# Ordering the tensor engine's first gate/up matmuls against the scalar engine's evacuation of the weight-remainder PSUM banks where the prologue meets the first tile

A Trainium2 kernel in raw Bass, reviewed for correctness before it was run.

## The reference

~~~python
import numpy as np
import jax
import jax.numpy as jnp
def _softmax(x, axis=-1):
    return jax.nn.softmax(x, axis=axis)
def _gelu(x):
    return jax.nn.gelu(x, approximate=True)
def _silu(x):
    return jax.nn.silu(x)
def _sigmoid(x):
    return jax.nn.sigmoid(x)
def _layernorm(x, axis=-1, eps=1e-05):
    m = jnp.mean(x, axis=axis, keepdims=True)
    v = jnp.var(x, axis=axis, keepdims=True)
    return (x - m) / jnp.sqrt(v + eps)
def _scatter_add(tgt, idx, src, axis=0):
    return tgt.at[idx].add(src)
def _segment_sum(src, seg, n):
    return jax.ops.segment_sum(src, seg, n)
kernel_name = 'mk_xattn_ffn_d1_seqx_r2_65e051'
def setup_inputs(seed: int=0):
    np.random.seed(seed)
    _w = jnp.asarray
    def _rec_inputs():
        import jax
        import jax.numpy as jnp
        _rk = jax.random.key(seed)
        x = -0.000125 + 0.9999 * jax.random.normal(jax.random.fold_in(_rk, 1), (32, 256, 512), jnp.float32)
        _lenS = 256 - jax.random.randint(jax.random.fold_in(_rk, 7), (32,), 0, max(1, 256 // 4) + 1, jnp.int32)
        _lenS2 = 256 - jax.random.randint(jax.random.fold_in(_rk, 8), (32,), 0, max(1, 256 // 4) + 1, jnp.int32)
        _ctx_1024P = jax.random.normal(jax.random.fold_in(_rk, 11), (32, 16, 512), jnp.float32)
        _ctx_1024c = jax.random.dirichlet(jax.random.fold_in(_rk, 511), 0.3 * jnp.ones((16,), jnp.float32), (32, 256))
        _ctx_1024t = jnp.einsum('bsk,bkd->bsd', _ctx_1024c, _ctx_1024P)
        _ctx_1024t = _ctx_1024t * jax.lax.rsqrt(jnp.mean(jnp.square(_ctx_1024t)) + 1e-12) * 0.953939
        ctx_1024 = -1.52775e-05 + 0.999936 * (_ctx_1024t + 0.3 * jax.random.normal(jax.random.fold_in(_rk, 611), (32, 256, 512), jnp.float32))
        return (x, ctx_1024)
    x, ctx_1024 = _rec_inputs()
    def _L0_xattn_setup():
        import jax, jax.numpy as jnp
        import numpy as np
        G = 8
        SCALE = 0.125
        RESID = 1.0
        EPS = 1e-05
        key = jax.random.key(seed)
        ks = jax.random.split(key, 9)
        B, C, D = (64, 256, 512)
        s = 0.02
        return {'inp_q': jax.random.normal(ks[0], (B, C, D), jnp.float32), 'inp_k': jax.random.normal(ks[1], (B, C, D), jnp.float32), 'inp_v': jax.random.normal(ks[2], (B, C, D), jnp.float32), 'Wt': jax.random.normal(ks[3], (C, C), jnp.float32) * s, 'Wp': jax.random.normal(ks[4], (C, C), jnp.float32) * s, 'Wg': jax.random.normal(ks[5], (C, C), jnp.float32) * s, 'Wz': jax.random.normal(ks[6], (G, C // G, C // G), jnp.float32) * s, 'gamma': jax.random.normal(ks[7], (C,), jnp.float32), 'beta': jax.random.normal(ks[8], (C,), jnp.float32)}
    _L0_xattn_all = _L0_xattn_setup()
    _L0_xattn_in = {k: v for k, v in _L0_xattn_all.items() if k in ('Wt', 'Wp', 'Wg', 'Wz', 'gamma', 'beta')}
    del _L0_xattn_all
    def _L0_ffn_setup():
        import jax, jax.numpy as jnp
        import numpy as np
        BLOCK = 16
        _GRID = jnp.array([0.0, 0.5, 1.0, 1.5, 2.0, 3.0, 4.0, 6.0], dtype=jnp.float32)
        _MID = jnp.array([0.25, 0.75, 1.25, 1.75, 2.5, 3.5, 5.0], dtype=jnp.float32)
        def fp4_quant_dequant(x):
            shape = x.shape
            xb = x.reshape(shape[:-1] + (shape[-1] // BLOCK, BLOCK))
            scale = jnp.max(jnp.abs(xb), axis=-1, keepdims=True) / 6.0
            scale = jnp.maximum(scale, jnp.float32(1e-12))
            xn = xb / scale
            idx = jnp.searchsorted(_MID, jnp.abs(xn))
            q = _GRID[idx] * jnp.sign(xn) * scale
            return q.reshape(shape)
        def fp4_linear(x, w):
            xq = fp4_quant_dequant(x)
            wq = fp4_quant_dequant(w)
            return jnp.einsum('bsk,nk->bsn', xq, wq)
        key = jax.random.key(seed)
        k1, k2, k3, k4 = jax.random.split(key, 4)
        H, I = (512, 1408)
        x = jax.random.normal(k1, (4, 2048, H), dtype=jnp.float32)
        w_gate = jax.random.normal(k2, (I, H), dtype=jnp.float32) * 0.02
        w_up = jax.random.normal(k3, (I, H), dtype=jnp.float32) * 0.02
        w_down = jax.random.normal(k4, (H, I), dtype=jnp.float32) * 0.02
        return {'x': x, 'w_gate': w_gate, 'w_up': w_up, 'w_down': w_down}
    _L0_ffn_all = _L0_ffn_setup()
    _L0_ffn_in = {k: v for k, v in _L0_ffn_all.items() if k in ('w_gate', 'w_up', 'w_down')}
    del _L0_ffn_all
    return {'x': x, 'ctx_1024': ctx_1024, 'L0_xattn_Wt': _L0_xattn_in['Wt'], 'L0_xattn_Wp': _L0_xattn_in['Wp'], 'L0_xattn_Wg': _L0_xattn_in['Wg'], 'L0_xattn_Wz': _L0_xattn_in['Wz'], 'L0_xattn_gamma': _L0_xattn_in['gamma'], 'L0_xattn_beta': _L0_xattn_in['beta'], 'L0_ffn_w_gate': _L0_ffn_in['w_gate'], 'L0_ffn_w_up': _L0_ffn_in['w_up'], 'L0_ffn_w_down': _L0_ffn_in['w_down']}
def reference(x, ctx_1024, L0_xattn_Wt, L0_xattn_Wp, L0_xattn_Wg, L0_xattn_Wz, L0_xattn_gamma, L0_xattn_beta, L0_ffn_w_gate, L0_ffn_w_up, L0_ffn_w_down):
    import jax
    import jax.numpy as jnp
    def _L0_xattn_ref(inp_q, inp_k, inp_v, Wt, Wp, Wg, Wz, gamma, beta):
        import jax, jax.numpy as jnp
        import numpy as np
        G = 8
        SCALE = 0.125
        RESID = 1.0
        EPS = 1e-05
        b, C, d = inp_v.shape
        cg = C // G
        t = jnp.einsum('oc,bcd->bod', Wt, inp_v)
        p = jnp.einsum('oc,bcd->bod', Wp, inp_q)
        g = jnp.einsum('oc,bcd->bod', Wg, inp_k)
        tg = t.reshape(b, G, cg, d)
        pg = p.reshape(b, G, cg, d)
        gg = g.reshape(b, G, cg, d)
        att = jnp.einsum('bgcd,bgcd->bg', pg, gg) * SCALE
        x = att[:, :, None, None] * tg
        x = jnp.einsum('goc,bgcd->bgod', Wz, x)
        mean = x.mean(axis=(2, 3), keepdims=True)
        var = x.var(axis=(2, 3), keepdims=True)
        xn = (x - mean) / jnp.sqrt(var + EPS)
        xn = xn.reshape(b, C, d) * gamma[None, :, None] + beta[None, :, None]
        return xn + inp_v * RESID
    def _L0_ffn_ref(x, w_gate, w_up, w_down):
        import jax, jax.numpy as jnp
        import numpy as np
        BLOCK = 16
        _GRID = jnp.array([0.0, 0.5, 1.0, 1.5, 2.0, 3.0, 4.0, 6.0], dtype=jnp.float32)
        _MID = jnp.array([0.25, 0.75, 1.25, 1.75, 2.5, 3.5, 5.0], dtype=jnp.float32)
        def fp4_quant_dequant(x):
            shape = x.shape
            xb = x.reshape(shape[:-1] + (shape[-1] // BLOCK, BLOCK))
            scale = jnp.max(jnp.abs(xb), axis=-1, keepdims=True) / 6.0
            scale = jnp.maximum(scale, jnp.float32(1e-12))
            xn = xb / scale
            idx = jnp.searchsorted(_MID, jnp.abs(xn))
            q = _GRID[idx] * jnp.sign(xn) * scale
            return q.reshape(shape)
        def fp4_linear(x, w):
            xq = fp4_quant_dequant(x)
            wq = fp4_quant_dequant(w)
            return jnp.einsum('bsk,nk->bsn', xq, wq)
        gate = fp4_linear(x, w_gate)
        y = fp4_linear(x, w_up)
        h = jax.nn.silu(gate) * y
        return fp4_linear(h, w_down)
    x = x + _L0_xattn_ref(_layernorm(x, axis=-1), ctx_1024, ctx_1024, L0_xattn_Wt, L0_xattn_Wp, L0_xattn_Wg, L0_xattn_Wz, L0_xattn_gamma, L0_xattn_beta)
    x = x + _L0_ffn_ref(_layernorm(x, axis=-1), L0_ffn_w_gate, L0_ffn_w_up, L0_ffn_w_down)
    return x
_drawn_inputs = setup_inputs
def setup_inputs(seed=0):
    import zlib
    import numpy as np
    out = dict(_drawn_inputs(seed))
    spreads = {}
    factors = {}
    for name, (base, spread) in spreads.items():
        noise = np.random.default_rng([zlib.crc32(name.encode()), seed]).standard_normal(out[name].shape)
        drawn = base * np.exp(spread * noise) if base else spread * noise
        out[name] = jnp.asarray(drawn.astype(out[name].dtype))
    for name, factor in factors.items():
        out[name] = (out[name] * factor).astype(out[name].dtype)
    return out
~~~

## The kernel before

This version failed with a data race:

~~~text
PsumBankConflict: PSUM bank conflict (core 0): Activation READ(pairs) and the earlier PE WRITE(pairs) both use PSUM bank 2, partitions 0-31, and nothing orders them: the earlier instruction is PE instruction #350 and engine Activation is only synchronized with PE instructions through #331. Two engines may not access one 2048-byte PSUM bank within the same 32-partition quadrant at the same time, reads included and whether or not their bytes overlap (here partitions 0-127 on PE and 0-127 on Activation): the bank is one single-ported RAM per partition and the hardware does not arbitrate. On trn2 the NEFF runs to completion and NRT reports TRAINIUM_NC_ERROR_TYPE_PSUM_COLLISION (NRT_EXEC_COMPLETED_WITH_ERR, code 1004), a colliding read can return corrupted data and a colliding Activation or DVE write is mostly dropped; measured for every pairing of a PE write, an Activation read or write and a DVE read or write in one block, clean across quadrants and across banks. Order the two with a semaphore wait, or put them on different banks. (neuron-cc's scheduler fences such pairs, in a pass concourse does not run; Tile serializes the accesses to each PSUM bank.)
Prior Instruction I-632 :  PE Matmult wait:S[x_lo_done]>=1 out=[dt.float32@pairs_set+1024:[[2048, 128], [1, 352]]] in=[dt.float16@w_gate_hi_set:[[5632, 128], [1, 352]], dt.float16@xT0_hi_set:[[512, 128], [1, 128]]] start_tensor_calc=True stop_tensor_calc=False tile_size=(128, 128) tile_position=(0, 0) 
[cut]
~~~

Parts that the change does not touch are left out, as marked.

~~~python
from contextlib import ExitStack
import concourse.bass as bass
from concourse import mybir
P = 128
F32 = mybir.dt.float32
F16 = mybir.dt.float16
F32R = mybir.dt.float32r
U32 = mybir.dt.uint32
ALU = mybir.AluOpType
ACT = mybir.ActivationFunctionType
AX_X = mybir.AxisListType.X
RMAX = bass.bass_isa.ReduceOp.max
BLK = 16
EPS = 1e-5
SCALE = 0.125
SIXTH = 1.0 / 6.0
TINY = 1e-12
EXPONENT = 0x7F800000
SNAP = 1.5 * 2.0 ** 22
SNAP_BELOW = 1.0 - 2.0 ** -22
XS = 2.0 ** 8
QS = 2.0 ** 10
# ... lines 23 to 29 left out
def build(nc, x, ctx_in, Wt, Wp, Wg, Wz, gamma, beta, w_gate, w_up, w_down, out):
    NB, C, D = x.shape
    H = w_gate.shape[0]
    G = Wz.shape[0]
    CG = C // G
    HT = C // P
    NT = NB * HT
    KD = D // P
    KH = H // P
    GROUPS = 4
    GW = H // GROUPS
    XB, HB = D // BLK, H // BLK
    SETS = [(0, 4), (4, 4), (8, 3)]
    assert HT == 2 and KD == 4 and KH == 11 and GW <= 512 and GW % BLK == 0 and CG == 32
    WCOLS = KD * H
    WCH = WCOLS // H
    HALF = WCOLS // 2
    PARTS = ((0, 0), (0, 1), (1, 0))
    with ExitStack() as stack:
        def sb(name, shape, dt=F32):
            return stack.enter_context(nc.sbuf_tensor(name, shape, dt))
        def psum(name, shape, dt=F32):
            return stack.enter_context(nc.psum_tensor(name, shape, dt))
        def sem(name):
            return stack.enter_context(nc.semaphore(name))
# ... lines 55 to 148 left out
        w_rest_done = sem("w_rest_done")
        w_lo_done = sem("w_lo_done")
        x_loaded = sem("x_loaded")
        c_loaded = sem("c_loaded")
# ... lines 153 to 232 left out
            if m < 2:
                for r in range(KH):
                    cols = [r * D + k * P for k in range(KD)]
                    weight_sets.append((m, cols, (cols[-1] + P - 1) // H,
                                        [w1[m][part][:, :, r * P:(r + 1) * P] for part in range(2)]))
            else:
                for r in range(KD):
                    for k0, nk in SETS:
                        cols = [r * H + (k0 + k) * P for k in range(nk)]
                        weight_sets.append((m, cols, r,
                                            [w2[part][:, k0:k0 + nk, r * P:(r + 1) * P] for part in range(2)]))
        sets_of_half = sum(1 for m, cols, *_ in weight_sets if m * WCOLS + cols[0] < HALF)
        def staged_half(f):
            return up_staged[:, (f - 2) * HALF:(f - 1) * HALF] if f in (2, 3) else raw[:, (0, 1, 0, 0, 2, 0)[f], :]
        def staged(m, col, width):
            return staged_half(2 * m + col // HALF)[:, col % HALF:col % HALF + width]
        def sets_of_chunk(n):
            return [(k, m, cols, dst) for k, (m, cols, chunk, dst) in enumerate(weight_sets) if WCH * m + chunk == n]
        PHASES = 3 * WCH + 1
        FINAL = sets_of_chunk(3 * WCH - 1)
        assert len(FINAL) == 3
        def rest_bank(k):
            return obank if k >= FINAL[0][0] else pairs[:, 1, k % 2, :]
        block = stack.enter_context(nc.Block())
        @block.sync
        def _(sp):
            def load_x(b):
                at_least(sp, q_norm, HT * b)
                at_least(sp, xc_ready, HT * b)
                sp.dma_start(x_in[:], x_dram[b]).then_inc(x_loaded, 16)
            def load_ctx(b):
                at_least(sp, c_ready, HT * b)
                at_least(sp, xc_ready, HT * b)
                sp.dma_start(c_in[:], c_dram[b]).then_inc(c_loaded, 16)
            def load_raw(f):
                m, n = divmod(f, 2)
                dst = staged_half(f)
                if m == 2:
                    sp.dma_start(dst.rearrange("p (r k) -> p r k", k=H),
                                 raw_dram[m][:, 2 * n:2 * n + 2, :]).then_inc(raw_loaded[f], 16)
                else:
                    r, rest = divmod(HALF, D)
                    whole = dst[:, 0:r * D] if n == 0 else dst[:, rest:]
                    part = dst[:, r * D:] if n == 0 else dst[:, 0:rest]
                    sp.dma_start(whole.rearrange("p (r k) -> p r k", k=D),
                                 raw_dram[m][:, n * (r + 1):n * (r + 1) + r, :]).then_inc(raw_loaded[f], 16)
                    sp.dma_start(part, raw_dram[m][:, r, n * rest:(n + 1) * rest]).then_inc(raw_loaded[f], 16)
            def store(j, s):
                sp.wait_ge(o_ready, j + 1)
                sp.dma_start(o_dram[j], o_sb[:, s, :]).then_inc(o_written[s], 16)
            load_x(0)
            for f in range(2):
                load_raw(f)
            for f in range(2, 5):
                load_raw(f)
            load_x(1)
            load_ctx(1)
            sp.wait_ge(w_rest_done, sets_of_half)
            load_raw(5)
            def body(i):
                ahead = not isinstance(i, int) or i + 2 < NB
                for s in range(HT):
                    j = HT * i + s
                    if ahead and s == 0:
                        load_x(i + 2)
                    if ahead and s == 1:
                        load_ctx(i + 2)
                    if not isinstance(j, int) or j > 0:
                        store(j - 1, 1 - s)
            body(0)
            with sp.Fori(1, NB - 2) as i:
                body(i)
            body(NB - 2)
            body(NB - 1)
            store(NT - 1, 1)
            for s in range(2):
                sp.wait_ge(o_written[s], 16 * (NT // 2))
        @block.tensor
        def _(pe):
            def scores(t, s, pair):
                pe.wait_ge(q_ready, (t - s) + HT)
                for n, (wT, src, done) in enumerate(((wpT, q_parts, p_done), (wgT, c_parts, g_done),
                                                     (wuT, c_parts, u_done))):
                    if n == 1:
                        pe.wait_ge(c_ready, (t - s) + HT)
                    if n == 2:
                        at_least(pe, u_copied, t)
                        at_least(pe, w_ready, t)
                    dst = ubank[:, :] if n == 2 else pairs[:, pair, n, :]
                    for k in range(HT):
                        for wpart, part in PARTS:
                            mm = pe.matmul(dst, wT[wpart][:, k, s * P:(s + 1) * P], src[part][:, k, :],
                                           start=(k == 0 and wpart == 0 and part == 0), stop=(k == HT - 1 and wpart == 1))
                    mm.then_inc(done, 1)
            def group_means(t):
                pe.wait_ge(u_copied, t + 1)
                pe.wait_ge(pg_summed, t + 1)
                pe.wait_ge(rowst_ready, t + 1)
                pe.matmul(ubank[:, 0:3], gmean[:, :], rowst[:, :], start=True, stop=True).then_inc(grp_done, 1)
            def group_spread(t):
                pe.wait_ge(sq_steps, 2 * t + 2)
                pe.wait_ge(grp_copied, t + 1)
                pe.matmul(ubank[:, 4:5], gmean[:, :], att[:, 1:2], start=True, stop=True).then_inc(spread_done, 1)
            def turn_x(t, bank):
                pe.wait_ge(xq_ready, t + 1)
                for k in range(KD):
                    mm = pe.transpose(bank[:, k * P:(k + 1) * P], xq[:, k * P:(k + 1) * P], ident[:, :])
                mm.then_inc(x_turned, 1)
            def turn_h(j, r):
                pe.wait_ge(hq_ready, 3 * j + r + 1)
                k0, nk = SETS[r]
                for k in range(nk):
                    mm = pe.transpose(tbank[:, (r + 1) % 2, k, :], hq[:, (k0 + k) * P:(k0 + k + 1) * P], ident[:, :])
                mm.then_inc(h_turned, 1)
            def hidden(j, s, c):
                pair = (s + 1 + c) % 2
                for k in range(KD):
                    for part, wpart in PARTS:
                        for n in range(2):
                            mm = pe.matmul(pairs[:, pair, n, 0:GW], xT[s][part][:, k, :],
                                           w1[n][wpart][:, k, c * GW:(c + 1) * GW],
                                           start=(k == 0 and part == 0 and wpart == 0), stop=(k == KD - 1 and part == 1))
                mm.then_inc(gu_done, 1)
            def output(j):
                at_least(pe, o_ready, j)
                for r, (k0, nk) in enumerate(SETS):
                    pe.wait_ge(h_lo_done, 3 * j + r + 1)
                    for k in range(k0, k0 + nk):
                        for part, wpart in PARTS:
                            mm = pe.matmul(obank[:, :], hT[part][:, k, :], w2[wpart][:, k, :],
                                           start=(k == 0 and part == 0 and wpart == 0), stop=(k == KH - 1 and part == 1))
                mm.then_inc(o_done, 1)
            def turn_weights(weight_set):
                k, m, cols, _ = weight_set
                pe.wait_ge(w_q_done, WCH * m + weight_sets[k][2] + 1)
                at_least(pe, w_hi_done, k - 1)
                for c, col in enumerate(cols):
                    mm = pe.transpose(tbank[:, k % 2, c, :], staged(m, col, P), ident[:, :])
                mm.then_inc(w_turned, 1)
            def turn_weights_again(weight_set):
                k, m, cols, _ = weight_set
                at_least(pe, w_lo_done, k if weight_set in FINAL else k - 1)
                for c, col in enumerate(cols):
                    pe.matmul(rest_bank(k)[:, c * P:(c + 1) * P], staged(m, col, P), ident[:, :],
                              start=(c == 0), stop=False)
            def rest_of_weights(weight_set):
                k, _, cols, dst = weight_set
                pe.wait_ge(w_hi_done, k + 1)
                pe.matmul(rest_bank(k)[:, 0:len(cols) * P].rearrange("p (c n) -> p c n", n=P), minus_ident[:, :], dst[0],
                          start=False, stop=True).then_inc(w_rest_done, 1)
            pe.wait_ge(ident_made, 2)
            pe.wait_ge(attw_loaded, 48)
            for n in range(2):
                for k in range(HT):
                    for s in range(HT):
                        mm = pe.transpose(tbank[:, n, k * HT + s, :], w_nat[:, 1 + n, s, k * P:(k + 1) * P], ident[:, :])
                mm.then_inc(attw_in_psum, 1)
            pe.wait_ge(diag_loaded, 16 * G)
            for s in range(HT):
                mm = pe.transpose(obank[:, s * P:(s + 1) * P], wz_bd[:, s, :], ident[:, :])
            mm.then_inc(attw_in_psum, 1)
            pe.wait_ge(attw_copied, 3)
            pe.wait_ge(attw_split, 1)
            for k in range(HT):
                for s in range(HT):
                    mm = pe.matmul(tbank[:, 0, k * HT + s, :], w_nat[:, 0, s, k * P:(k + 1) * P], wzT[:, s, :],
                                   start=True, stop=True)
            mm.then_inc(attw_in_psum, 1)
            pe.wait_ge(attw_split, 3)
            pe.wait_ge(consts_made, 1)
            pe.wait_ge(minus_made, 1)
            for n in range(PHASES):
                sets = sets_of_chunk(n - 2)
                for one, before in zip(sets + [None], [None] + sets):
                    if one:
                        turn_weights(one)
                    if before:
                        rest_of_weights(before)
                    if one:
                        turn_weights_again(one)
                t, step = divmod(n - 1, 6)
                if step == 0 and 0 <= t < HT:
                    at_least(pe, pg_summed, t)
                    scores(t, t, 0)
                    group_means(t)
                if step == 1 and t < HT:
                    group_spread(t)
                if n == 7:
                    turn_x(0, obank)
            def body(i):
                more = not isinstance(i, int) or i + 1 < NB
                for s in range(HT):
                    j = HT * i + s
                    first = isinstance(j, int) and j == 0
                    if more:
                        at_least(pe, h_done, GROUPS * (j - 1) + 3)
                        if first:
                            pe.wait_ge(pg_summed, 2)
                        scores(j + 2, s, s)
                    pe.wait_ge(x_lo_done, j + 1)
                    for c in range(GROUPS):
                        if c == 1 and more:
                            pe.wait_ge(pg_summed, j + 3)
                        else:
                            at_least(pe, h_done, GROUPS * j + (c - 1 if c else 0))
                        hidden(j, s, c)
                        if first:
                            a, b, last = FINAL
                            for step, one in (((turn_weights, a), (turn_weights, b), (turn_weights_again, a)),
                                              ((rest_of_weights, a),),
                                              ((turn_weights, last), (turn_weights_again, b), (rest_of_weights, b)),
                                              ((turn_weights_again, last), (rest_of_weights, last)))[c]:
                                step(one)
                        if c > 0 and not first:
                            if c != 2:
                                at_least(pe, h_lo_done, 3 * (j - 1) + (c - 2 if c == 3 else 0))
                            turn_h(j - 1, c - 1)
                        if c == 1 and more:
                            group_means(j + 2)
                        if c == 2 and more:
                            group_spread(j + 2)
                    if not first:
                        output(j - 1)
                    if more or s == 0:
                        if first:
                            pe.wait_ge(w_lo_done, len(weight_sets))
                        at_least(pe, h_lo_done, 3 * (j - 1) + 2)
                        turn_x(j + 1, tbank[:, 0].rearrange("p k n -> p (k n)"))
            body(0)
            with pe.Fori(1, NB - 2) as i:
                body(i)
            body(NB - 2)
            body(NB - 1)
            for r in range(3):
                pe.wait_ge(h_lo_done, 3 * (NT - 1) + max(r - 1, 0))
                turn_h(NT - 1, r)
            output(NT - 1)
        @block.scalar
        def _(act):
            def copy_p(t, pair):
                act.wait_ge(p_done, t + 1)
                at_least(act, pg_summed, t)
                nc.scalar.copy(p_sb[:, :], pairs[:, pair, 0, :]).then_inc(p_copied, 1)
            def copy_u(t):
                act.wait_ge(u_done, t + 1)
                at_least(act, u_stats, t)
                at_least(act, v_ready, t)
                nc.scalar.copy(u_sb[:, :], ubank[:, :]).then_inc(u_copied, 1)
            def affine(t):
                act.wait_ge(aff_steps, 8 * t + 8)
                at_least(act, x1_ready, t)
                nc.scalar.activation(v_sb[:, :], u_sb[:, :], ACT.Identity, bias=att[:, 10:11],
                                     scale=att[:, 8:9]).then_inc(v_ready, 1)
            def split_hi(dst, bank, n, turned, count, done):
                act.wait_ge(turned, count)
                nc.scalar.copy(dst, tbank[:, bank, 0:n, :]).then_inc(done, 1)
            def ctx_hi(b):
                act.wait_ge(c_loaded, 16 * b + 16)
                at_least(act, u_done, HT * b)
                nc.scalar.copy(c_parts[0][:, :, :], c_in[:, :, :]).then_inc(c_hi_done, 1)
            def q_hi(b):
                act.wait_ge(q_norm, HT * b + HT)
                at_least(act, p_done, HT * b)
                nc.scalar.copy(q_parts[0][:, :, :], q[:, :, :]).then_inc(q_hi_done, 1)
            def snap(buf, exp_done, count, done):
                act.wait_ge(exp_done, count)
                nc.scalar.activation(buf, buf, ACT.Relu, bias=snap_minus[:, :], scale=SNAP).then_inc(done, 1)
            def weights_hi(weight_set):
                k, _, cols, dst = weight_set
                split_hi(dst[0], k % 2, len(cols), w_turned, k + 1, w_hi_done)
            def weights_lo(weight_set):
                k, _, cols, dst = weight_set
                act.wait_ge(w_rest_done, k + 1)
                nc.scalar.copy(dst[1], rest_bank(k)[:, 0:len(cols) * P].rearrange("p (c n) -> p c n",
                                                                                 n=P)).then_inc(w_lo_done, 1)
            for n, w in enumerate((Wt, Wp, Wg)):
                act.dma_start(w_nat[:, n], w.rearrange("(h p) c -> p h c", p=P)).then_inc(attw_loaded, 16)
            act.dma_start(c_in[:], c_dram[0]).then_inc(c_loaded, 16)
            act.wait_ge(diag_zeroed, 1)
            for g in range(G):
                r = (g % (P // CG)) * CG
                act.dma_start(wz_bd[r:r + CG, g // (P // CG), r:r + CG], Wz[g]).then_inc(diag_loaded, 16)
            with nc.allow_non_contiguous_dma("512 numbers"):
                for n, w in enumerate((gamma, beta)):
                    act.dma_start(gb[:, n, :], w.rearrange("(h p) -> p h", p=P)).then_inc(vectors_loaded, 16)
            act.wait_ge(ident_made, 2)
            nc.scalar.activation(minus_ident[:, :], ident[:, :], ACT.Identity, scale=-1.0).then_inc(minus_made, 1)
            for n, (dst, src) in enumerate(((wpT[0], tbank[:, 0]), (wgT[0], tbank[:, 1]), (wzT, obank), (wuT[0], tbank[:, 0]))):
                act.wait_ge(attw_in_psum, n + 1)
                nc.scalar.copy(dst[:, :, :].rearrange("p a b -> p (a b)"),
                               obank[:, 0:HT * P] if n == 2 else src.rearrange("p a b -> p (a b)")).then_inc(attw_copied, 1)
                if n == 1:
                    ctx_hi(0)
            q_hi(0)
            act.wait_ge(consts_made, 1)
            for n in range(PHASES):
                if n < 3 * WCH:
                    snap(wm[n % 2], w_exp_done, n + 1, w_snap_done)
                sets = sets_of_chunk(n - 2)
                for one, before in zip(sets + [None], [None] + sets):
                    if one:
                        weights_hi(one)
                    if before:
                        weights_lo(before)
                t, step = divmod(n - 1, 6)
                if 0 <= t < HT:
                    if step == 0:
                        copy_p(t, 0)
                        copy_u(t)
                    if step == 2:
                        affine(t)
                if n == 5:
                    snap(xm[:, :], x_exp_done, 1, x_snap_done)
                if n == 7:
                    act.wait_ge(x_turned, 1)
                    nc.scalar.copy(xT[0][0][:, :, :].rearrange("p k n -> p (k n)"), obank[:, :]).then_inc(x_hi_done, 1)
                    ctx_hi(1)
                if n == 9:
                    q_hi(1)
            def body(i):
                ahead = not isinstance(i, int) or i + 2 < NB
                more = not isinstance(i, int) or i + 1 < NB
                for s in range(HT):
                    j = HT * i + s
                    first = isinstance(j, int) and j == 0
                    if more:
                        copy_p(j + 2, s)
                    if not first:
                        snap(hm[:, :], h_exp_done, j, h_snap_done)
                    if more:
                        copy_u(j + 2)
                    if ahead and s == 1:
                        ctx_hi(i + 2)
                    for c in range(GROUPS):
                        act.wait_ge(gu_done, GROUPS * j + c + 1)
                        at_least(act, h_done, GROUPS * j + c - 1)
                        if first and c == 0:
                            act.wait_ge(w_q_done, 3 * WCH)
                        nc.scalar.activation(silu[:, c % 2, :], pairs[:, (s + 1 + c) % 2, 0, 0:GW], ACT.Silu,
                                             scale=w_unit[:, 0:1]).then_inc(silu_done, 1)
                        if first:
                            for one in (FINAL[0:2], (), FINAL[2:], ())[c]:
                                weights_hi(one)
                            for one in ((), FINAL[0:1], FINAL[1:2], FINAL[2:])[c]:
                                weights_lo(one)
                        if c == 0 and ahead and s == 1:
                            q_hi(i + 2)
                        if c > 0 and not first:
                            k0, nk = SETS[c - 1]
                            split_hi(hT[0][:, k0:k0 + nk, :], c % 2, nk, h_turned, 3 * (j - 1) + c, h_hi_done)
                        if c == 2 and (more or s == 0):
                            snap(xm[:, :], x_exp_done, j + 2, x_snap_done)
                        if c == 2 and more:
                            affine(j + 2)
                    if more or s == 0:
                        split_hi(xT[1 - s][0][:, :, :], 0, KD, x_turned, j + 2, x_hi_done)
            body(0)
            with act.Fori(1, NB - 2) as i:
                body(i)
            body(NB - 2)
            body(NB - 1)
            snap(hm[:, :], h_exp_done, NT, h_snap_done)
            for r, (k0, nk) in enumerate(SETS):
                split_hi(hT[0][:, k0:k0 + nk, :], (r + 1) % 2, nk, h_turned, 3 * (NT - 1) + r + 1, h_hi_done)
        @block.vector
        def _(dve):
            def to_y(y, src, rinv, done):
                nc.vector.scalar_tensor_tensor(out=blocks(y), in0=blocks(src), scalar=SNAP_BELOW, in1=over_block(rinv),
                                               op0=ALU.mult, op1=ALU.mult).then_inc(done, 1)
            def power(m, y, done):
                nc.vector.tensor_scalar(m.bitcast(U32), y.bitcast(U32), EXPONENT, None, ALU.bitwise_and).then_inc(done, 1)
            def snap_add(y, m, done):
                nc.vector.scalar_tensor_tensor(out=y, in0=m, scalar=SNAP, in1=y, op0=ALU.add, op1=ALU.add).then_inc(done, 1)
            def snap_back(y, m, done):
                nc.vector.scalar_tensor_tensor(out=y, in0=m, scalar=SNAP, in1=y, op0=ALU.add,
                                               op1=ALU.subtract).then_inc(done, 1)
            def to_q(q_out, y, scale, factor, done):
                nc.vector.scalar_tensor_tensor(out=blocks(q_out), in0=blocks(y), scalar=-factor, in1=over_block(scale),
                                               op0=ALU.mult, op1=ALU.mult).then_inc(done, 1)
            def block_max(dst, src, done):
                nc.vector.tensor_reduce(dst, blocks(src), AX_X, ALU.max, apply_absolute_value=True).then_inc(done, 1)
            def fp4_scale(dst, amax, done):
                nc.vector.tensor_scalar(dst, amax, SIXTH, TINY, ALU.mult, ALU.max).then_inc(done, 1)
            def split_lo(dst, hi, bank, n, hi_done, count, done):
                dve.wait_ge(hi_done, count)
                nc.vector.tensor_tensor(dst, tbank[:, bank, 0:n, :], hi, ALU.subtract).then_inc(done, 1)
            def ln1(b):
                dve.wait_ge(x_loaded, 16 * b + 16)
                for s in range(HT):
                    nc.vector.bn_stats(ln1_st[:, s, :], x_in[:, s, :]).then_inc(ln1_stats, 16 // HT)
                for s in range(HT):
                    wait_apart(dve, vectors_loaded, ln1_stats, 16 * b + 16)
                    nc.vector.bn_aggr(ln1_mv[:, s, :], ln1_st[:, s, :]).then_inc(ln1_mean, 1)
            def normalise1(b):
                dve.wait_ge(ln1_rstd, b + 1)
                at_least(dve, q_ready, HT * b)
                for s in range(HT):
                    nc.vector.tensor_scalar(q[:, s, :], x_in[:, s, :], ln1_mv[:, s, 0:1], ln1_rs[:, s, 1:2],
                                            ALU.subtract, ALU.mult).then_inc(q_norm, 1)
            def sum_pg(t, pair):
                at_least(dve, grp_done, t)
# ... lines 634 to 834 left out
            def body(i):
                more = not isinstance(i, int) or i + 1 < NB
                ahead = not isinstance(i, int) or i + 2 < NB
                for s in range(HT):
                    j = HT * i + s
                    t = j + 2
                    first = isinstance(j, int) and j == 0
                    quant_x = more or s == 0
                    if more:
                        sum_pg(t, s)
                    if not first:
                        h_snap_add(j - 1)
                    if more:
                        u_moments(t)
                    if not first:
                        h_snap_back(j - 1)
                    if more:
                        u_mean(t)
                    if not first:
                        h_finish(j - 1)
                    for c in range(GROUPS):
                        if c == 3 and quant_x:
                            x_finish(j + 1)
                        gated(j, s, c)
                        if c > 0 and not first:
                            k0, nk = SETS[c - 1]
                            split_lo(hT[1][:, k0:k0 + nk, :], hT[0][:, k0:k0 + nk, :], c % 2, nk, h_hi_done,
# ... lines 862 to 890 left out
                    if quant_x:
                        split_lo(xT[1 - s][1][:, :, :], xT[1 - s][0][:, :, :], 0, KD, x_hi_done, j + 2, x_lo_done)
                    if not first:
                        emit(j - 1, 1 - s, 16 * (i - 1) if s == 0 else 16 * i)
            body(0)
# ... lines 896 to 1028 left out
_INS = ["x", "ctx_1024", "L0_xattn_Wt", "L0_xattn_Wp", "L0_xattn_Wg", "L0_xattn_Wz", "L0_xattn_gamma",
        "L0_xattn_beta", "L0_ffn_w_gate", "L0_ffn_w_up", "L0_ffn_w_down"]
def kernel(**inputs):
# ... lines 1032 to 1037 left out
    for name in _INS:
        a = _np.ascontiguousarray(inputs[name])
        arrays[f"in_{name}"] = a
        args.append(nc.dram_tensor(f"in_{name}", a.shape, _mybir.dt.from_np(a.dtype), kind="ExternalInput").ap())
    out = nc.dram_tensor("out_0", arrays["in_x"].shape, _mybir.dt.float32, kind="ExternalOutput").ap()
# ... lines 1043 to 1046 left out
~~~

## The change

The prologue transposes each quantised weight set, copies its fp16 high part, forms the remainder in PSUM with an identity matmul minus the high part, and has ScalarE copy that remainder out. Sets 0 to 30 use the two banks of `pairs[:, 1]` for this. The last three sets are deferred into the first tile and use `obank`. The edit makes TensorE wait, in the first tile only, until the remainder copies of all sets before the deferred ones have finished, so that the first `hidden` call can take over `pairs[:, 1]`.

~~~diff
--- before.py
+++ after.py
@@ -429,8 +429,10 @@
                         if first:
                             pe.wait_ge(pg_summed, 2)
                         scores(j + 2, s, s)
                     pe.wait_ge(x_lo_done, j + 1)
+                    if first:
+                        pe.wait_ge(w_lo_done, FINAL[0][0])
                     for c in range(GROUPS):
                         if c == 1 and more:
                             pe.wait_ge(pg_summed, j + 3)
                         else:
~~~

## The check

The check is the build for the chip, then a run in the instruction-level simulator with its race detector on. The run must end, and the outputs must be finite and agree with the reference within bounds. The ways it can end:

A. it passes
B. a data race: two accesses to the same memory (SBUF, PSUM or DRAM) that nothing orders, a PSUM bank conflict among them
C. a semaphore race: a wait that different increments can meet, or an increment or clear that is not ordered with a wait and can change what the wait sees
D. deadlock or hang: instructions wait on each other for ever, whether the build finds the cycle, the simulator stops, or the run times out
E. NaN or inf turns up in an output or on the way
F. wrong values: finite, but they differ from the reference by more than the check allows
G. a read of memory that was never written or still holds another tile's data, or an access out of bounds
H. the build refuses the kernel: no space, an operand or instruction that the hardware rules do not allow, or a check of the builder such as low-precision accumulation
I. the chip stops the program with an error

## The review, before the run

**The reported conflict.** `weight_sets` holds 11 + 11 + 12 = 34 entries. `FINAL` is chunk 11, sets 31 to 33, so `FINAL[0][0]` is 31. `hidden(0, 0, 0)` has `pair = (0 + 1 + 0) % 2 = 1` and writes `pairs[:, 1, 0]` (bank 2) and `pairs[:, 1, 1]` (bank 3).

The report's numbers fit one reader. `scores(2, 0, 0)` issues 3 × 2 × 3 = 18 matmuls, #332 to #349, so #331 is `rest_of_weights` of set 30 and #350 is the first `hidden` matmul. The ACT read is therefore `weights_lo` of set 30, in `pairs[:, 1, 0]`. Set 29 uses the sibling bank.

**Does the wait cover it?** In the code shown, only `weights_lo` increments `w_lo_done`, by one per set, in order on ACT. `pe.wait_ge(w_lo_done, FINAL[0][0])` therefore means sets 0 to 30 have been read, both banks included. The count is neither one short nor one over.

**Can the wait block?** Sets 28 to 30 are chunk 10, handled at n = 12, the last phase. ACT reaches them before its `body(0)` and needs only `w_rest_done >= 31`, which PE raises before its own `body(0)`. There is no cycle.

**Other uses of `pairs` in the first body.**
- c=1 uses pair 0 and waits for `pg_summed >= 3`, so score tile 2 has been consumed.
- c=2 returns to pair 1 with `h_done >= 1`; c=3 returns to pair 0 with `h_done >= 2`.
- At j=1, `scores(3, 1, 1)` waits for `h_done >= 3`, which covers c=2 of j=0.

**`obank` for the deferred sets.** Its last earlier user is `turn_x(0, obank)`, closed by `x_lo_done >= 1`. `turn_weights_again` for 31, 32 and 33 waits for `w_lo_done` 31, 32 and 33, so each remainder is read before the next overwrites it. `output(0)` comes after `pe.wait_ge(w_lo_done, len(weight_sets))`, which is 34.

**`tbank`.** Sets 31, 32 and 33 take banks 1, 0 and 1 with `w_hi_done` at least 30, 31 and 32; each wait covers the set two earlier. `turn_x(1)` in bank 0 follows `w_hi_done >= 34`, which `rest_of_weights` of set 33 has already waited for. `turn_h(0, 0)` in bank 1 follows that same wait.

**Deadlock walk over tile 0.**
- PE c=0 turns 31 and 32; ACT c=0 copies both high parts after its first silu.
- PE c=1 finishes remainder 31; ACT c=1 reads it.
- PE c=2 turns 33 and finishes remainder 32. ACT c=2 copies high 33 and low 32 before its x snap and affine.
- PE c=3 finishes remainder 33; ACT c=3 reads it, then waits for `x_turned >= 2`, for which PE needs `w_lo_done >= 34`.

Every wait is met by an earlier instruction of the other queue.

**Accumulation bits.** `start=(c == 0)` clears the bank, the later columns overwrite on clear bits, and the minus-identity matmul accumulates on set bits. `FINAL` repeats the same 4, 4, 3 column shapes as the earlier m=2 sets.

**Staging.** The deferred sets read `raw[:, 0]`. That slot was reloaded after `w_rest_done >= 6`, and sets 0 to 5 are exactly those starting in the first half. No load shown touches it later.

**Build and numerics.** The edit adds one semaphore wait and no operand. The arithmetic is unchanged.

**Least trusted place.** The deferred sets and everything after PE #350 come later in PE's program than the reported conflict, and the DVE part of the tile body is partly left out. A body buffer sharing memory with `raw` or the weight scratch would be invisible here. `act.wait_ge(w_q_done, 3 * WCH)` before the first silu shows that ordering against the end of quantisation was considered.

Chances: A 0.76, B 0.10, C 0.02, D 0.04, E 0.01, F 0.04, G 0.02, H 0.005, I 0.005.

Forecast: A.

## The result

The version passed the check.

## Why

**The reported race.** `weight_sets` has 11 + 11 + 12 = 34 entries and `FINAL` holds sets 31, 32 and 33. `rest_bank` puts set 30 in `pairs[:, 1, 0, :]` and set 29 in `pairs[:, 1, 1, :]`. `hidden(0, 0, 0)` computes `pair = (s + 1 + c) % 2` as 1, so it writes both of those banks. ScalarE reads them in `weights_lo`.

In the earlier version, PE's last knowledge of those reads before this point came from `turn_weights_again` of set 30. It waited for `w_lo_done` 29, which covers sets 0 to 28 only. `pe.wait_ge(x_lo_done, j + 1)` says nothing about the remainder copies of the last prologue phase. The failing run reports bank 2. It names the first `hidden` instruction, and ACT synchronized only through PE #331. Eighteen score matmuls lie between #331 and #350, which fits set 30's read.

**What the wait does.** `pe.wait_ge(w_lo_done, FINAL[0][0])` is a wait for 31. In the code shown, `weights_lo` adds one per set, in set order on one engine, so 31 means sets 0 to 30 are read. Both banks are covered.

A wait for 30 would have left set 30 open, which is the reported conflict. A wait on `w_rest_done` would only have ordered PE with its own matmul, not with the ACT read. Neither was run.

**Why it does not block.** In ACT's program, `weights_lo` of set 30 comes in phase 12, before ACT's `body(0)`. It needs `w_rest_done` 31, which PE raises in its own phase 12. The earlier code already held this wait: `turn_weights_again` of set 31, at c = 0, asks for `w_lo_done` 31. The change adds the same threshold in front of `hidden`.

A wait for 32 or more at the new place would hang. PE would wait for the copy of set 31, whose transposes and remainder PE issues later in its own order (not run).

**Why once is enough.** `first` is true only for j = 0 in the unrolled `body(0)`. Afterwards no weight set uses `pairs`, and the `h_done` waits, with the `pg_summed` wait at c = 1, order its reuse.
- c = 2 of tile 0 returns to pair 1 after `h_done` 1.
- `scores(3, 1, 1)` waits for `h_done` 3.

**The deferred sets.** They share `obank` and are spaced by `at_least(pe, w_lo_done, k if weight_set in FINAL else k - 1)`. Sets 32 and 33 wait for 32 and 33, so each predecessor has been read. With k - 1 for them, set 32 could overwrite set 31 in the single bank (not run). `output(0)` comes after `pe.wait_ge(w_lo_done, len(weight_sets))`.

**What decides it.** The two runs differ by one wait. Without it the detector reported this pair of accesses; with it the whole check passed. The failing run's report, as printed, shows this one conflict and is cut, so for the code that follows the passing run is the only evidence from a run.

The evidence does not settle whether bank 3, with set 29, would have been reported separately, nor how close other waits are to being too weak. The VectorE half of the tile body is partly left out, so its orderings rest on the pass.

## On a chip

No chip run is shown. The PSUM page of the Trainium skill says that two engines on one bank and quadrant at the same time raise an error and can return wrong data; the added wait orders the pair by semaphore, so that part should not depend on timing. Numerics stay open: the skill's ScalarE page says the activation tables are approximations, and nothing shown tells how the chip's `ACT.Silu` compares with the simulator's.

## The review in hindsight

The forecast was right. The deciding step was to turn `FINAL[0][0]` into 31 and match it against one `w_lo_done` increment per set, so that "sets 0 to 30 have been read, both banks included". Tying the report's #331 and #350 to set 30 by counting the 18 score matmuls was a good check that the wait aims at the right reader.

One explanation can be made more exact. The review says the `w_lo_done` waits 31, 32 and 33 mean "each remainder is read before the next overwrites it". That holds for sets 32 and 33. Set 31's predecessors were in `pairs`, so its wait counts copies out of `pairs`, not out of `obank`, whose last earlier tenant was the transposed x. Seen plainly, that wait is the same threshold the change adds a little earlier. Moving it earlier is harmless because, in the code shown, ACT's copy of set 30 needs nothing that PE issues between the two places.

The sentence "Every wait is met by an earlier instruction of the other queue" was walked for PE and ACT only. VectorE's part is partly left out, so this is a limit rather than an error.

## What to carry to other kernels

When a PSUM bank passes from a prologue to a main loop, find the last reader of the old use and check that the first writer of the new use is ordered behind that read, here by a wait on the semaphore raised by that read; a wait on the one raised by the producing matmul does not do that. Count the threshold from the increments: where one engine raises them in order, one too low leaves the last reader open, and one too high can wait for work the same engine issues later. When one bank is reported, check whether the same instruction group writes a sibling bank with an open reader, and choose a count that covers both.
